# Placement of the expert-weight scans among the attention units of each batch

A Trainium2 kernel in raw Bass, reviewed for correctness before it was run.

## The reference

~~~python
import numpy as np
import jax
import jax.numpy as jnp
def _softmax(x, axis=-1):
    return jax.nn.softmax(x, axis=axis)
def _gelu(x):
    return jax.nn.gelu(x, approximate=True)
def _silu(x):
    return jax.nn.silu(x)
def _sigmoid(x):
    return jax.nn.sigmoid(x)
def _layernorm(x, axis=-1, eps=1e-05):
    m = jnp.mean(x, axis=axis, keepdims=True)
    v = jnp.var(x, axis=axis, keepdims=True)
    return (x - m) / jnp.sqrt(v + eps)
def _scatter_add(tgt, idx, src, axis=0):
    return tgt.at[idx].add(src)
def _segment_sum(src, seg, n):
    return jax.ops.segment_sum(src, seg, n)
kernel_name = 'mk_flamingo_gated_d1_seqx_r4_ee61b5'
def setup_inputs(seed: int=0):
    np.random.seed(seed)
    _w = jnp.asarray
    def _rec_inputs():
        import jax
        import jax.numpy as jnp
        _rk = jax.random.key(seed)
        x = -0.0002928 + 1 * jax.random.normal(jax.random.fold_in(_rk, 1), (4, 512, 256), jnp.float32)
        _lenS = 512 - jax.random.randint(jax.random.fold_in(_rk, 7), (4,), 0, max(1, 512 // 4) + 1, jnp.int32)
        _lenS2 = 512 - jax.random.randint(jax.random.fold_in(_rk, 8), (4,), 0, max(1, 512 // 4) + 1, jnp.int32)
        _ctx_1024P = jax.random.normal(jax.random.fold_in(_rk, 11), (4, 16, 256), jnp.float32)
        _ctx_1024c = jax.random.dirichlet(jax.random.fold_in(_rk, 511), 0.3 * jnp.ones((16,), jnp.float32), (4, 512))
        _ctx_1024t = jnp.einsum('bsk,bkd->bsd', _ctx_1024c, _ctx_1024P)
        _ctx_1024t = _ctx_1024t * jax.lax.rsqrt(jnp.mean(jnp.square(_ctx_1024t)) + 1e-12) * 0.953939
        ctx_1024 = -1.39393e-06 + 0.999914 * (_ctx_1024t + 0.3 * jax.random.normal(jax.random.fold_in(_rk, 611), (4, 512, 256), jnp.float32))
        _g = jax.random.normal(jax.random.fold_in(_rk, 9001), (2, 1), jnp.float32)
        _g = jnp.sign(_g) * jnp.maximum(jnp.abs(_g), 1.0) + (_g == 0) * 1.0
        g_xattn = _g[0]
        g_ffn = _g[1]
        return (x, ctx_1024, g_xattn, g_ffn)
    x, ctx_1024, g_xattn, g_ffn = _rec_inputs()
    def _L0_xattn_setup():
        import jax, jax.numpy as jnp
        import numpy as np
        B, T, N_EMBD, N_HEAD = (2, 512, 256, 16)
        HEAD = N_EMBD // N_HEAD
        WINDOW = 64
        key = jax.random.key(seed)
        kq, kk, kv, kw = jax.random.split(key, 4)
        q = jax.random.normal(kq, (B, T, N_EMBD), dtype=jnp.float32)
        k = jax.random.normal(kk, (B, T, N_EMBD), dtype=jnp.float32)
        v = jax.random.normal(kv, (B, T, N_EMBD), dtype=jnp.float32)
        W_proj = jax.random.normal(kw, (N_EMBD, N_EMBD), dtype=jnp.float32) * (1.0 / np.sqrt(N_EMBD))
        b_proj = jnp.zeros((N_EMBD,), dtype=jnp.float32)
        return {'q': q, 'k': k, 'v': v, 'W_proj': W_proj, 'b_proj': b_proj}
    _L0_xattn_all = _L0_xattn_setup()
    _L0_xattn_in = {k: v for k, v in _L0_xattn_all.items() if k in ('W_proj', 'b_proj')}
    del _L0_xattn_all
    def _L0_ffn_setup():
        import jax, jax.numpy as jnp
        import numpy as np
        B, T, D, I, E, K = (2, 512, 256, 512, 8, 2)
        key = jax.random.key(seed)
        ks = jax.random.split(key, 5)
        s_d = 1.0 / np.sqrt(D)
        s_i = 1.0 / np.sqrt(I)
        return {'x': jax.random.normal(ks[0], (B, T, D), dtype=jnp.float32), 'Wg': jax.random.normal(ks[1], (E, D), dtype=jnp.float32) * s_d, 'W1': jax.random.normal(ks[2], (E, I, D), dtype=jnp.float32) * s_d, 'W2': jax.random.normal(ks[3], (E, I, D), dtype=jnp.float32) * s_d, 'W3': jax.random.normal(ks[4], (E, D, I), dtype=jnp.float32) * s_i}
    _L0_ffn_all = _L0_ffn_setup()
    _L0_ffn_in = {k: v for k, v in _L0_ffn_all.items() if k in ('Wg', 'W1', 'W2', 'W3')}
    del _L0_ffn_all
    return {'x': x, 'ctx_1024': ctx_1024, 'g_xattn': g_xattn, 'g_ffn': g_ffn, 'L0_xattn_W_proj': _L0_xattn_in['W_proj'], 'L0_xattn_b_proj': _L0_xattn_in['b_proj'], 'L0_ffn_Wg': _L0_ffn_in['Wg'], 'L0_ffn_W1': _L0_ffn_in['W1'], 'L0_ffn_W2': _L0_ffn_in['W2'], 'L0_ffn_W3': _L0_ffn_in['W3']}
def reference(x, ctx_1024, g_xattn, g_ffn, L0_xattn_W_proj, L0_xattn_b_proj, L0_ffn_Wg, L0_ffn_W1, L0_ffn_W2, L0_ffn_W3):
    import jax
    import jax.numpy as jnp
    def _L0_xattn_ref(q, k, v, W_proj, b_proj):
        import jax, jax.numpy as jnp
        import numpy as np
        B, T, N_EMBD, N_HEAD = (2, 512, 256, 16)
        HEAD = N_EMBD // N_HEAD
        WINDOW = 64
        Bsz, Tlen, _ = q.shape
        qh = q.reshape(Bsz, Tlen, N_HEAD, HEAD).transpose(0, 2, 1, 3)
        kh = k.reshape(Bsz, Tlen, N_HEAD, HEAD).transpose(0, 2, 1, 3)
        vh = v.reshape(Bsz, Tlen, N_HEAD, HEAD).transpose(0, 2, 1, 3)
        scale = 1.0 / np.sqrt(HEAD)
        scores = jnp.einsum('bhqd,bhkd->bhqk', qh, kh) * scale
        idx = jnp.arange(Tlen)
        dist = jnp.abs(idx[None, :] - idx[:, None])
        scores = jnp.where(dist[None, None] > WINDOW, -jnp.inf, scores)
        attn = jax.nn.softmax(scores, axis=-1)
        y = jnp.einsum('bhqk,bhkd->bhqd', attn, vh)
        y = y.transpose(0, 2, 1, 3).reshape(Bsz, Tlen, N_EMBD)
        return y @ W_proj.T + b_proj
    def _L0_ffn_ref(x, Wg, W1, W2, W3):
        import jax, jax.numpy as jnp
        import numpy as np
        B, T, D, I, E, K = (2, 512, 256, 512, 8, 2)
        scores = jnp.einsum('btd,ed->bte', x, Wg)
        topk_scores, topk_idx = jax.lax.top_k(scores, K)
        topk_probs = jax.nn.softmax(topk_scores, axis=-1)
        h1 = jnp.einsum('btd,eid->btei', x, W1)
        h2 = jnp.einsum('btd,eid->btei', x, W2)
        h = jax.nn.silu(h1) * h2
        expert_out = jnp.einsum('btei,edi->bted', h, W3)
        gating = jnp.sum(jax.nn.one_hot(topk_idx, E, dtype=x.dtype) * topk_probs[..., None], axis=-2)
        return jnp.einsum('bte,bted->btd', gating, expert_out)
    x = x + jnp.tanh(g_xattn[0]) * _L0_xattn_ref(_layernorm(x, axis=-1), ctx_1024, ctx_1024, L0_xattn_W_proj, L0_xattn_b_proj)
    x = x + jnp.tanh(g_ffn[0]) * _L0_ffn_ref(_layernorm(x, axis=-1), L0_ffn_Wg, L0_ffn_W1, L0_ffn_W2, L0_ffn_W3)
    return x
_drawn_inputs = setup_inputs
def setup_inputs(seed=0):
    import zlib
    import numpy as np
    out = dict(_drawn_inputs(seed))
    spreads = {'L0_xattn_b_proj': (0.0, 0.1)}
    factors = {}
    for name, (base, spread) in spreads.items():
        noise = np.random.default_rng([zlib.crc32(name.encode()), seed]).standard_normal(out[name].shape)
        drawn = base * np.exp(spread * noise) if base else spread * noise
        out[name] = jnp.asarray(drawn.astype(out[name].dtype))
    for name, factor in factors.items():
        out[name] = (out[name] * factor).astype(out[name].dtype)
    return out
~~~

## The kernel before

This version passed the check below.

Parts that the change does not touch are left out, as marked.

~~~python
from contextlib import ExitStack
import numpy as np
import concourse.bass as bass
from concourse import mybir
F32 = mybir.dt.float32
BF16 = mybir.dt.bfloat16
F16 = mybir.dt.float16
U32 = mybir.dt.uint32
I32 = mybir.dt.int32
ALU = mybir.AluOpType
ACT = mybir.ActivationFunctionType
AX = mybir.AxisListType
P = 128
B, T, D = 4, 512, 256
H, HD, WINDOW = 16, 16, 64
E, FI, TOPK = 8, 512, 2
NTOK = B * T
TPB = T // P
NT = NTOK // P
DB, FB = D // P, FI // P
EPS = 1e-5
Q_SCALE = 1.0 / HD ** 0.5
QUAD = 32
BAND = QUAD + 2 * WINDOW
PARTS = 6 * HD
ROWS = PARTS + 3
GROUP = 4
NG = H // GROUP
SLOTS_OF = (((0, 1, 2), (3, 5), (4,)), ((2, 3, 4), (1, 5), (0,)))
NEG = -1e30
REGION = NTOK + P
NTILES = NTOK * TOPK // P + E - 1
SPARE = E - 1
ROW = D + 2
CHUNK = DB * FI
NCHUNKS = 3 * E
STAGES = (0, 1, 2, 0, 1, 2, 0, 1, 3, 4, 5, 6, 2, 0, 1, 3)
def stage_of(i):
    n = i - E
    before = [m for m in range(n) if STAGES[m] == STAGES[n]]
    return STAGES[n], len(before) + 1, before[-1] + E if before else (E - 1 if STAGES[n] == 2 else None)
X_SCALE = 2.0 ** 11
SPLIT_ORDER = ([(0, e) for e in range(E)] + [(w, e) for w in (1, 2) for e in range(E // 2)] +
               [(w, e) for w in (1, 2) for e in range(E // 2, E)])
SLOTS = TOPK * NTOK
C_ID, C_MS, C_MT = 0, P, P + 3 * BAND
C_UP = C_MT + 2 * P
C_ONE = C_UP + P
NCB = C_ONE + P
C_IOTA, C_REG = NCB, NCB + E
C_TILE = C_REG + E
C_DEST = C_TILE + NTILES
C_P = C_DEST + NT
NCF = C_P + 1
SHEADS = [(0, 3), (3, 3), (6, 3), (9, 3), (12, 2), (14, 2)]
NS = len(SHEADS)
P_BUFS = 3
PAIR = 2
def constants():
    c = np.zeros((P, NCF), np.float32)
    p = np.arange(P)
    c[:, C_ID:C_ID + P] = np.eye(P)
    for kind in range(3):
        ms = c[:, C_MS + kind * BAND:C_MS + (kind + 1) * BAND]
        col = np.arange(BAND)[None, :]
        q = (p % QUAD)[:, None]
        ms[(col < q) | (col > q + 2 * WINDOW)] = NEG
        key = (p // QUAD * QUAD)[:, None] - WINDOW + col
        if kind == 0:
            ms[key < 0] = NEG
        if kind == 2:
            ms[key >= P] = NEG
    col = np.arange(2 * P)[None, :]
    mt = c[:, C_MT:C_MT + 2 * P]
    mt[(col < p[:, None]) | (col > p[:, None] + 2 * WINDOW)] = NEG
    c[:, C_UP:C_UP + P] = p[:, None] < p[None, :]
    c[:, C_ONE:C_ONE + P] = 1.0
    c[:, C_IOTA:C_IOTA + E] = np.arange(E)
    c[:, C_REG:C_REG + E] = np.arange(E) * REGION
    c[:, C_TILE:C_TILE + NTILES] = np.arange(NTILES)
    c[:, C_DEST:C_DEST + NT] = TOPK * (np.arange(NT)[None, :] * P + p[:, None])
    c[:, C_P] = p
    pad = np.zeros((E + SPARE, P, ROW), np.float32)
    pad[:, :, D] = SLOTS + np.arange(E + SPARE)[:, None] * P + p[None, :]
    return c, pad
SCAN_UNIT = (5, 6, 7, 8, 9, 10, 11, 12)
PREPARE = {2: ["ln1"], 3: ["xn"], 4: ["qturn"], 13: ["kpart1"], 14: ["ksplit", "qpart1"], 15: ["qsplit"]}
def prepare(b, names):
    made = {"kpart1": ("part1", b, 0), "ksplit": ("split", b, 0), "qpart1": ("part1", b, 1), "qsplit": ("split", b, 1)}
    return [made.get(name, (name, b)) for name in names]
def schedule():
    steps = [("ln1", 0), ("part1", 0, 0), ("split", 0, 0), ("stack", 0, 0), ("xn", 0), ("vcopy", 0), ("qturn", 0),
             ("part1", 0, 1), ("split", 0, 1), ("stack", 0, 1), ("ln1", 1), ("xn", 1)]
    between = {2: [("part1", 1, 0)], 6: [("split", 1, 0), ("stack", 1, 0), ("vcopy", 1)],
               10: [("qturn", 1), ("part1", 1, 1)], 13: [("split", 1, 1), ("stack", 1, 1)]}
    for u in range(NS * TPB):
        steps += [("smax", 0, u)] + between.get(u, [])
    steps += [("mrow", 0), ("mturn", 0)]
    splits = 0
    for b in range(B):
        first, last = (1, 12) if b == 0 else (5, 13)
        taken = 0
        for v in range(4 * NG):
            due = taken
            if b + 1 < B and first <= v:
                due = min(NS * TPB, -(-NS * TPB * (v + 1 - first) // (last - first)))
            banks = [("smax", b + 1, u) for u in range(taken, due)]
            taken = due
            steps.append(("score", b, v, 0))
            if b == B - 1 and splits:
                steps.append(("wlow", splits - 1))
            steps += banks[0:1]
            steps.append(("score", b, v, 1))
            steps += banks[1:2]
            if v >= 1:
                steps.append(("pv", b, v - 1))
                if v % 4 == 0:
                    steps.append(("yout", b, v // 4 - 1))
                if v % 4 == 1 and v > 1:
                    steps.append(("yturn", b, v // 4 - 1))
                    steps.append(("ynorm", b, v // 4 - 1))
            elif b > 0:
                steps.append(("pv", b - 1, 4 * NG - 1))
                steps.append(("yout", b - 1, NG - 1))
            steps += banks[2:]
            if b > 0:
                steps += post(b - 1, v)
            if 2 <= b + 1 < B and v == 0:
                steps += [("stack", b + 1, 0), ("stack", b + 1, 1), ("vcopy", b + 1)]
            if b + 1 < B and v == last - 1:
                steps.append(("mrow", b + 1))
            if b + 1 < B and v == last:
                steps.append(("mturn", b + 1))
            if b < B - 1:
                steps += [("wscan", E * b + e) for e in range(E) if SCAN_UNIT[e] == v]
                if b == B - 2:
                    steps += {14: [("wpower",)]}.get(v, [])
            else:
                steps += {0: [("wturn",)], 1: [("wcast",)]}.get(v, [])
                if v >= 2:
                    steps.append(("whigh", splits))
                    splits += 1
            if b + 2 < B:
                steps += prepare(b + 2, PREPARE.get(v, []))
    steps.append(("pv", B - 1, 4 * NG - 1))
    steps.append(("yout", B - 1, NG - 1))
    b = B - 1
    highs, lows = iter(range(splits, NCHUNKS)), iter(range(splits - 1, NCHUNKS))
    last = [("yturn", b, NG - 1), "high", ("ynorm", b, NG - 1), ("pturn", b, 0), ("pturn", b, 1), "high", "low", "low",
            ("proj", b, 0), "high", "low", ("proj", b, 1), ("ln2", b), "high", "low", ("xn2", b), "high", ("gturn", b, 0),
            ("gturn", b, 1), "high", "low", ("gate", b, 0), ("gate", b, 1), ("top2", b, 0), ("rank", b, 0),
            ("gates", b, 0), "high", "low", ("top2", b, 1), ("rank", b, 1), ("gates", b, 1), ("send", b, 0),
            ("send", b, 1), ("table",)]
    for step in last:
        steps.append(("whigh", next(highs)) if step == "high" else ("wlow", next(lows)) if step == "low" else step)
    steps += [("whigh", i) for i in highs] + [("wlow", i) for i in lows]
    return steps
def routed(b, part):
    if b == B - 1:
        return TPB // 2 * part, TPB // 2 * (part + 1), b + part
    return 0, TPB, b
def post(b, v):
    steps = [[], [("yturn", b, NG - 1), ("ynorm", b, NG - 1)], [("pturn", b, 0)], [("proj", b, 0), ("pturn", b, 1)],
             [("proj", b, 1)], [("ln2", b)], [("xn2", b)], [("gturn", b, 0)], [("gate", b, 0)], [("gturn", b, 1)],
             [("gate", b, 1)], [("top2", b, 0)], [("rank", b, 0), ("gates", b, 0), ("send", b, 0)]]
    return steps[v] if v < len(steps) else []
def build(nc, x, ctx_in, ctx_t, g_xattn, g_ffn, wp, bp, wg, w1, w2, w3, cst, pad, ones, out, xs, yt):
    steps = schedule()
    pm_use = {}
    for step in steps:
        if step[0] in ("wturn", "wcast", "mturn", "yturn", "pturn", "proj", "gturn", "gate", "rank"):
            pm_use[step] = len(pm_use) + 1
    with ExitStack() as stack:
        def sb(name, shape, dt=F32):
            return stack.enter_context(nc.sbuf_tensor(name, shape, dt))
        def bank(name, n=1):
            return stack.enter_context(nc.psum_tensor(name, [P, 512 * n], F32))
        def sem(name):
            return stack.enter_context(nc.semaphore(name))
        CF, CB = sb("CF", [P, NCF]), sb("CB", [P, NCB], BF16)
        X = sb("X", [P, NT, D])
        C = sb("C", [P, 2, TPB, D])
        VA = sb("VA", [P, 2, TPB, H, 2 * HD])
        XN = sb("XN", [P, TPB, DB, HD, H // DB])
        PART = sb("PART", [P, 2, 3, DB, T], BF16)
        RES = sb("RES", [P, DB, T])
        QS = sb("QS", [P, 2, H, T], BF16)
        KS = sb("KS", [P, 2, H, T], BF16)
        PR = sb("PR", [P, P_BUFS, GROUP, 2 * P])
        W1S = sb("W1S", [P, 1 + E, CHUNK])
        CT = W1S[:, 0, :].rearrange("p (b t) -> p b t", b=DB)
        WRAW = W1S[:, 1:1 + E, :]
        WP, WG, BT = sb("WP", [P, DB, D]), sb("WG", [P, DB, E]), sb("BT", [P, D])
        YS = sb("YS", [P, T])
        YN = sb("YN", [P, TPB, D])
        YR = sb("YR", [P, TPB, GROUP])
        TS = sb("TS", [P, 2, DB, P])
        XR = sb("XR", [P, TPB, TOPK, ROW])
        XRH = [XR[:, :, k, 0:D].bitcast(F16) for k in range(TOPK)]
        XN2 = XN[:, :, :, :, :].rearrange("p t b c h -> p t (b c h)")
        ST1, MV = sb("ST1", [P, TPB, 6]), sb("MV", [P, B, TPB, 2])
        ST2, MV2 = sb("ST2", [P, TPB, 6]), sb("MV2", [P, TPB, 2])
        VE, RS, HALF = sb("VE", [P, 2, TPB]), sb("RS", [P, B, TPB]), sb("HALF", [P, TPB])
        VE2, RS2 = sb("VE2", [P, TPB]), sb("RS2", [P, TPB])
        GT = sb("GT", [P, 2])
        TG = sb("TG", [P, 2])
        MX, MR = sb("MX", [P, 2, TPB, H]), sb("MR", [P, TPB, H])
        MS = sb("MS", [P, TPB, 3, H], BF16)
        MT = sb("MT", [3 * H, 2, T], BF16)
        SC = sb("SC", [P, TPB, E])
        M8, I8 = sb("M8", [P, TPB, 8]), sb("I8", [P, TPB, 8], U32)
        IDF = sb("IDF", [P, TPB, TOPK])
        OH = sb("OH", [P, TOPK, TPB, E])
        PICK = sb("PICK", [P, TPB, E])
        AB, AC = sb("AB", [P, TPB, E], BF16), sb("AC", [P, TPB + 1, E], BF16)
        DF = sb("DF", [P, TPB])
        EX = sb("EX", [P, TPB])
        G2 = sb("G2", [P, TPB, TOPK])
        SLOT, HIT = sb("SLOT", [P, TPB, E]), sb("HIT", [P, TPB, E])
        POSF, POS = sb("POSF", [P, TPB, TOPK]), sb("POS", [P, TPB, TOPK], U32)
        MXW, MW = sb("MXW", [P, 3, E]), sb("MW", [P, 3])
        WE = sb("WE", [P, 3], I32)
        EM, DG = sb("EM", [3, 1]), sb("DG", [3, 3])
        WE2 = sb("WE2", [P, 3])
        UP = sb("UP", [P, 3], I32)
        DOWN = sb("DOWN", [P, 3])
        IDH = sb("IDH", [P, P], F16)
        PPOS = sb("PPOS", [1, E], I32)
        CNT, TIL, END = sb("CNT", [P, E]), sb("TIL", [P, E], I32), sb("END", [P, E])
        TILF, ONE8 = sb("TILF", [P, E]), sb("ONE8", [P, E])
        PAST, BEF = sb("PAST", [1, NTILES, E]), sb("BEF", [1, NTILES, E])
        TE, TB, TR = sb("TE", [1, NTILES]), sb("TB", [1, NTILES]), sb("TR", [1, NTILES])
        TX = sb("TX", [1, 2, NTILES], I32)
        DI = sb("DI", [P, 4], U32)
        WF = [W1S[:, :, :].rearrange("p e i -> p (e i)").bitcast(F16),
              KS[:, :, :, :].rearrange("p a h t -> p (a h t)").bitcast(F16),
              QS[:, :, :, :].rearrange("p a h t -> p (a h t)").bitcast(F16)]
        arena = VA[:, :, :, :, :].rearrange("p a t h c -> p (a t h c)")
        STAGE = [C[:, 0, :, :].rearrange("p t d -> p (t d)"), C[:, 1, :, :].rearrange("p t d -> p (t d)"),
                 W1S[:, E, :]] + [arena[:, CHUNK * i:CHUNK * (i + 1)] for i in range(4)]
        SIL = arena[:, 0:2 * FI].rearrange("p (n i) -> p n i", n=2)
        HS = arena[:, 2 * FI:4 * FI].rearrange("p (n i) -> p n i", n=2)
        HH = arena[:, 4 * FI:6 * FI].bitcast(F16).rearrange("p (n s i) -> p n s i", n=2, s=2)
        HT = arena[:, 6 * FI:8 * FI].bitcast(F16).rearrange("p (n s b t) -> p n s b t", n=2, s=2, b=FB)
        arena2 = PR[:, :, :, :].rearrange("p a h t -> p (a h t)")
        XI = arena2[:, 0:4 * ROW].rearrange("p (n r) -> p n r", n=4)
        YO = arena2[:, 4 * ROW:4 * ROW + 4 * D].rearrange("p (n d) -> p n d", n=4)
        XT = arena2[:, 4 * ROW + 4 * D:4 * ROW + 6 * D].bitcast(F16).rearrange("p (n s b t) -> p n s b t", n=2, s=2, b=DB)
        PAD = PART[:, :, :, :, :].rearrange("p s n b t -> p (s n b t)").bitcast(F32)[:, 0:E * ROW].rearrange(
            "p (e r) -> p e r", e=E)
        YC = W1S[:, 0:NT * TOPK * D // CHUNK, :].rearrange("p e i -> p (e i)").rearrange("p (t k d) -> p t k d", t=NT, k=TOPK)
        PT = [bank("PT0"), bank("PT1")]
        PS = [bank("PS0"), bank("PS1")]
        PK = [bank("PK0"), bank("PK1")]
        PY = bank("PY")
        PM = bank("PM")
        tail = {("pturn", B - 1, 0): PT[0], ("pturn", B - 1, 1): PT[1], ("proj", B - 1, 0): PS[0],
                ("proj", B - 1, 1): PS[1], ("gturn", B - 1, 0): PK[0], ("gturn", B - 1, 1): PK[1],
                ("gate", B - 1, 0): PM, ("gate", B - 1, 1): PY,
                ("rank", B - 1, 0): PT[0], ("rank", B - 1, 1): PT[1]}
        tail_ts = [TS, RES[:, :, :].rearrange("p b t -> p (b t)")[:, 0:2 * D].rearrange(
            "p (t b q) -> p t b q", t=2, b=DB)]
        def bank_of(step):
            return tail.get(step, PM)
        def ts_of(step):
            return tail_ts[step[2]] if step in tail else TS
        P1, P2 = [PT[0], PS[0]], [PT[1], PS[1]]
        PHT, PXT, PYO = PK, PM, PY
        const_in = sem("const_in")
        x_in = [sem(f"x_in{b}") for b in range(B)]
        ctx_in_ready = [sem(f"ctx_in{b}") for b in range(B)]
        small_in, pad_in, spare_out = (sem(n) for n in (
            "small_in", "pad_in", "spare_out"))
        ones_in, w_in, cb_ready = sem("ones_in"), sem("w_in"), sem("cb_ready")
        setup_done, tanh_done, bias_done = sem("setup_done"), sem("tanh_done"), sem("bias_done")
        pool_step, dve_step, act_step = sem("pool_step"), sem("dve_step"), sem("act_step")
        var_ready, rstd_ready, var2_ready, rstd2_ready = (sem(n) for n in (
            "var_ready", "rstd_ready", "var2_ready", "rstd2_ready"))
        ct_in = [sem(f"ct_in{b}") for b in range(B)]
        xn_ready, q_turned, v_ready, x_biased = sem("xn_ready"), sem("q_turned"), sem("v_ready"), sem("x_biased")
        part1_ready = [sem("k_part1_ready"), sem("q_part1_ready")]
        parts_ready = [sem("k_parts_ready"), sem("q_parts_ready")]
        stack_in = [sem("k_stack_in"), sem("q_stack_in")]
        s_ready, max_taken = sem("s_ready"), sem("max_taken")
        mrow_ready = sem("mrow_ready")
        mrow_in = [sem("mrow_in0"), sem("mrow_in1")]
# ... lines 287 to 1110 left out
_OUT = (B, T, D)
def kernel(**inputs):
# ... lines 1113 to 1138 left out
    args = {k: nc.dram_tensor(k, v.shape, mybir.dt.from_np(v.dtype), kind="ExternalInput").ap()
            for k, v in arrays.items()}
    out = nc.dram_tensor("out", (NTOK, D), F32, kind="ExternalOutput").ap()
    xs = nc.dram_tensor("xs", (E * REGION + SPARE * P, ROW), F32, kind="Internal").ap()
    yt = nc.dram_tensor("yt", (SLOTS + (E + SPARE) * P, D), F32, kind="Internal").ap()
# ... lines 1144 to 1147 left out
~~~

## The change

The kernel finds one power-of-two scale per expert weight matrix by scanning the 24 raw weight chunks while attention runs, eight chunks in each of the first three batches. `SCAN_UNIT` says which of a batch's sixteen units carries each scan. The new table spreads the scans over units 4 to 15 instead of packing them into 5 to 12, so that several fall where the row-maximum work for the next batch is finished. The scans then compete less with `smax` and the post-attention steps.

~~~diff
--- before.py
+++ after.py
@@ -82,9 +82,9 @@
     c[:, C_P] = p
     pad = np.zeros((E + SPARE, P, ROW), np.float32)
     pad[:, :, D] = SLOTS + np.arange(E + SPARE)[:, None] * P + p[None, :]
     return c, pad
-SCAN_UNIT = (5, 6, 7, 8, 9, 10, 11, 12)
+SCAN_UNIT = (4, 6, 8, 10, 12, 13, 14, 15)
 PREPARE = {2: ["ln1"], 3: ["xn"], 4: ["qturn"], 13: ["kpart1"], 14: ["ksplit", "qpart1"], 15: ["qsplit"]}
 def prepare(b, names):
     made = {"kpart1": ("part1", b, 0), "ksplit": ("split", b, 0), "qpart1": ("part1", b, 1), "qsplit": ("split", b, 1)}
     return [made.get(name, (name, b)) for name in names]
~~~

## The check

The check is the build for the chip, then a run in the instruction-level simulator with its race detector on. The run must end, and the outputs must be finite and agree with the reference within bounds. The ways it can end:

A. it passes
B. a data race: two accesses to the same memory (SBUF, PSUM or DRAM) that nothing orders, a PSUM bank conflict among them
C. a semaphore race: a wait that different increments can meet, or an increment or clear that is not ordered with a wait and can change what the wait sees
D. deadlock or hang: instructions wait on each other for ever, whether the build finds the cycle, the simulator stops, or the run times out
E. NaN or inf turns up in an output or on the way
F. wrong values: finite, but they differ from the reference by more than the check allows
G. a read of memory that was never written or still holds another tile's data, or an access out of bounds
H. the build refuses the kernel: no space, an operand or instruction that the hardware rules do not allow, or a check of the builder such as low-precision accumulation
I. the chip stops the program with an error

## The review, before the run

The edit touches only `SCAN_UNIT`. Its visible use is in `schedule()`, which emits `("wscan", E * b + e)` for the experts whose unit equals `v`. Buffers, banks and shapes stay as they were, so the question is what relied on the old positions.

**Scan against `wpower` (highest risk).** In batch `B - 2 = 2` the schedule also emits `{14: [("wpower",)]}.get(v, [])`. That 14 is a literal and did not move.
- Before: batch 2 emits scans 16 to 23 at v = 5 to 12. All 24 precede `wpower`.
- After: batch 2 emits scan 16 at v=4, 17 at 6, 18 at 8, 19 at 10, 20 at 12, 21 at 13 and 22 at 14. `wpower` follows at v=14, and scan 23 comes at v=15.

The scan list is added before `wpower` inside a unit, so scan 22 is still in time. Scan 23 is not: at `wpower` only 23 of `NCHUNKS = 24` scans have been emitted.

`MXW` is `[P, 3, E]`, one column per chunk, and `MW` is `[P, 3]`. `wpower` most plausibly reduces the first into the second, so it needs all 24 columns. The engine bodies are not shown, so the outcome depends on how that need is enforced.

1. **Both steps on one engine, counted wait.** Each scan needs a completion semaphore, because `WRAW[:, e]` is reloaded for the next matrix. The Trainium skill's VectorE page says in-order issue does not make a same-engine read after write safe, so `wpower` also needs a wait. The natural one is the scan semaphore at 24. The engine would hold at 23, with scan 23 behind the wait in its own stream. `wturn` then gets no `MW`, the PE stops in batch 3, and the run hangs.
2. **Same engine, wait on a running count.** If the wait covers only what was issued so far, as a `dve_step` counter might, `wpower` proceeds. It reads a column never written, which the simulator holds as NaN. That gives an uninitialised read.
3. **Different engines, counted wait.** `wpower` only waits one unit longer. Batch 2 has no `prepare` work, `smax` is finished by v=12, and `post` ends at v=12. A cross-engine cycle is then unlikely, and the version would pass.

Scan and reduction are the same kind of work on the same small tile, so one engine is likelier than two. A dedicated scan count is likelier than a running one, since the reload needs that count anyway.

**Reload of `WRAW[:, e]`.** Consecutive scans of one expert stay 16 units apart for every `e`, because the same table serves all three batches. Counts of the form `E*b + e + 1` remain monotone, since the table is strictly increasing. Safe.

**First scan one unit earlier.** Scan 0 moves from v=5 to v=4. Its load can only make it wait longer. Safe.

**Splits.** `("whigh", 0)` is emitted in batch 3 at v=2, after `wturn` at v=0 and `wcast` at v=1. Scan 23 at batch 2, v=15 precedes all three, so the raw chunk is not overwritten ahead of its scan. `STAGES` and `stage_of` concern split staging from chunk 8 on and do not use `SCAN_UNIT`. Safe.

**PSUM.** `pm_use` numbers steps by schedule order, and `wscan` and `wpower` are not in its list. `PM` turns are unchanged. Safe.

**Softmax pipeline.** `smax`, `mrow` and `mturn` depend on `first` and `last`, not on the scan table. Safe.

**Numerics.** With all 24 columns present the maxima, and so the scales, are the same as before. No new rounding appears.

**Least trusted place:** the fixed `14` for `wpower` against the last table entry, 15.

Chances: A 0.16, B 0.04, C 0.02, D 0.50, E 0.13, F 0.02, G 0.11, H 0.01, I 0.01.

Forecast: D.

## The result

The version deadlocked.

~~~text
DeadlockException: Deadlock detected!
simulate(): machine quiescent with 21 timeline(s) still parked — deadlock:
  core 0 I-1117: parked on SemWait { wait: SyncWait { sync_type: semaphore, id: 144, ant_name: Some("k_ready"), wait_mode: sem_ge_imm, wait_value: Some(99), wait_reg: None }, receive_overhead_ns: 8 }
  core 0 I-1119: parked on DeviceAcquire { device: Engine { engine: Activation, component: WAIT_STAGE }, role: OTHER, parts: DeviceParts { mask: 65535, mode: 0 } }
  core 0 I-1121: parked on DeviceAcquire { device: Engine { engine: Activation, component: WAIT_STAGE }, role: OTHER, parts: DeviceParts { mask: 65535, mode: 0 } }
  core 0 I-1997: parked on SemWait { wait: SyncWait { sync_type: semaphore, id: 173, ant_name: Some("w_scanned"), wait_mode: sem_ge_imm, wait_value: Some(24), wait_reg: None }, receive_overhead_ns: 7 }
  core 0 I-1999: parked on DeviceAcquire { device: Engine { engine: DVE, component: WAIT_STAGE }, role: OTHER, parts: DeviceParts { mask: 65535, mode: 0 } }
  core 0 I-2001: parked on DeviceAcquire { device: Engine { engine: DVE, component: WAIT_STAGE }, role: OTHER, parts: DeviceParts { mask: 65535, mode: 0 } }
  core 0 I-2003: parked on DeviceAcquire { device: Engine { engine: DVE, component: WAIT_STAGE }, role: OTHER, parts: DeviceParts { mask: 65535, mode: 0 } }
  core 0 I-2005: parked on DeviceAcquire { device: Engine { engine: DVE, component: WAIT_STAGE }, role: OTHER, parts: DeviceParts { mask: 65535, mode: 0 } }
  core 0 I-2007: parked on DeviceAcquire { device: Engine { engine: DVE, component: WAIT_STAGE }, role: OTHER, parts: DeviceParts { mask: 65535, mode: 0 } }
  core 0 I-2009: parked on DeviceAcquire { device: Engine { engine: DVE, component: WAIT_STAGE }, role: OTHER, parts: DeviceParts { mask: 65535, mode: 0 } }
  core 0 I-2011: parked on DeviceAcquire { device: Engine { engine: DVE, component: WAIT_STAGE }, role: OTHER, parts: DeviceParts { mask: 65535, mode: 0 } }
  core 0 I-2013: parked on DeviceAcquire { device: Engine { engine: DVE, component: WAIT_STAGE }, role: OTHER, parts: DeviceParts { mask: 65535, mode: 0 } }
  core 0 I-2019: parked on DeviceAcquire { device: Engine { engine: DVE, component: ISSUE_QUEUE }, role: OTHER, parts: DeviceParts { mask: 65535, mode: 0 } }
  core 0 I-210: parked on SemWait { wait: SyncWait { sync_type: semaphore, id: 178, ant_name: Some("w_low"), wait_mode: sem_ge_imm, wait_value: Some(8), wait_reg: None }, receive_overhead_ns: 0 }
  core 0 I-4745: parked on SemWait { wait: SyncWait { sync_type: semaphore, 
~~~

## The repair

A later version passed the same check. Against the failing version:

~~~diff
--- before.py
+++ after.py
@@ -77,19 +77,19 @@
     c[:, C_ONE:C_ONE + P] = 1.0
     c[:, C_IOTA:C_IOTA + E] = np.arange(E)
     c[:, C_REG:C_REG + E] = np.arange(E) * REGION
     c[:, C_TILE:C_TILE + NTILES] = np.arange(NTILES)
     c[:, C_DEST:C_DEST + NT] = TOPK * (np.arange(NT)[None, :] * P + p[:, None])
     c[:, C_P] = p
     pad = np.zeros((E + SPARE, P, ROW), np.float32)
     pad[:, :, D] = SLOTS + np.arange(E + SPARE)[:, None] * P + p[None, :]
     return c, pad
-SCAN_UNIT = (4, 6, 8, 10, 12, 13, 14, 15)
+SCAN_UNIT = (6, 7, 8, 9, 10, 11, 12, 13)
 PREPARE = {2: ["ln1"], 3: ["xn"], 4: ["qturn"], 13: ["kpart1"], 14: ["ksplit", "qpart1"], 15: ["qsplit"]}
 def prepare(b, names):
     made = {"kpart1": ("part1", b, 0), "ksplit": ("split", b, 0), "qpart1": ("part1", b, 1), "qsplit": ("split", b, 1)}
     return [made.get(name, (name, b)) for name in names]
 def schedule():
     steps = [("ln1", 0), ("part1", 0, 0), ("split", 0, 0), ("stack", 0, 0), ("xn", 0), ("vcopy", 0), ("qturn", 0),
              ("part1", 0, 1), ("split", 0, 1), ("stack", 0, 1), ("ln1", 1), ("xn", 1)]
     between = {2: [("part1", 1, 0)], 6: [("split", 1, 0), ("stack", 1, 0), ("vcopy", 1)],
                10: [("qturn", 1), ("part1", 1, 1)], 13: [("split", 1, 1), ("stack", 1, 1)]}
@@ -156,19 +156,19 @@
     steps += [("whigh", i) for i in highs] + [("wlow", i) for i in lows]
     return steps
 def routed(b, part):
     if b == B - 1:
         return TPB // 2 * part, TPB // 2 * (part + 1), b + part
     return 0, TPB, b
 def post(b, v):
     steps = [[], [("yturn", b, NG - 1), ("ynorm", b, NG - 1)], [("pturn", b, 0)], [("proj", b, 0), ("pturn", b, 1)],
              [("proj", b, 1)], [("ln2", b)], [("xn2", b)], [("gturn", b, 0)], [("gate", b, 0)], [("gturn", b, 1)],
-             [("gate", b, 1)], [("top2", b, 0)], [("rank", b, 0), ("gates", b, 0), ("send", b, 0)]]
+             [("gate", b, 1)], [], [("top2", b, 0)], [("rank", b, 0), ("gates", b, 0), ("send", b, 0)]]
     return steps[v] if v < len(steps) else []
 def build(nc, x, ctx_in, ctx_t, g_xattn, g_ffn, wp, bp, wg, w1, w2, w3, cst, pad, ones, out, xs, yt):
     steps = schedule()
     pm_use = {}
     for step in steps:
         if step[0] in ("wturn", "wcast", "mturn", "yturn", "pturn", "proj", "gturn", "gate", "rank"):
             pm_use[step] = len(pm_use) + 1
     with ExitStack() as stack:
         def sb(name, shape, dt=F32):
~~~

## Which parts matter

Each of these was run through the same check:

- only the part of the repair at lines 86 to 86 (from `SCAN_UNIT = (4, 6, 8, 10, 12, 13, 14, 15)`) of the failing version: passed the check
- only the part of the repair at lines 165 to 165 (from `[("gate", b, 1)], [("top2", b, 0)], [("rank", b, 0), ("gates", b, 0), `) of the failing version: deadlocked, as before

## Why

**The fault.** `SCAN_UNIT = (4, 6, 8, 10, 12, 13, 14, 15)` puts the last scan of each of the first three batches at unit 15. Another line of `schedule()` still fixes `wpower` at unit 14 of batch `B - 2`: `steps += {14: [("wpower",)]}.get(v, [])`.

Within one unit the scan list is appended before `wpower`. In batch 2 the code order is therefore scans 16 to 21 at units 4, 6, 8, 10, 12 and 13, then scan 22 and `wpower` at unit 14, then scan 23 at unit 15. Batches 0 and 1 contribute 16 scans, so 23 of `NCHUNKS = 24` scans stand before `wpower` and one stands after it. Under the old table the last scan was at unit 12, and all 24 came first.

**How the message arises.** I-1997 is parked on `w_scanned` with `wait_value: Some(24)`. The semaphore name and the value `3 * E = 24` match a wait for all scans, which is what `wpower` needs. Its body is not printed, so that match is an inference.

In code order the waiter (`wpower`, unit 14) comes first. The last thing it needs (scan 23, unit 15) comes later. Instructions I-1999 to I-2013 are parked on the `WAIT_STAGE` of `DVE`, and I-2019 on its `ISSUE_QUEUE`. This shows the Vector engine's stream blocked, with I-1997 evidently at its head. If scan 23 is in that stream, it waits behind an instruction that waits for scan 23's own increment, so the count stays at 23.

**The other parked waits.** One of them fits as a consequence. Suppose `k_ready` rises once per `score` step. Three batches give 3 × 32 = 96, and unit 0 of batch 3 gives 98. `wturn` follows at the end of that unit, and the 99th `score` comes after it. A TensorE stopped at `wturn` for want of `MW` would leave a wait for 99 unmet. The wait for `w_low` at 8 also fits, because the weight splits follow `wturn` and `wcast`. Neither semaphore's increments are printed.

**The repair.** `SCAN_UNIT = (6, 7, 8, 9, 10, 11, 12, 13)` ends at 13, one unit before the fixed 14. All 24 scans again precede `wpower` in code order. This removes the cycle itself; no wait is weakened.

The runs of parts decide it: the `SCAN_UNIT` line alone passed, and the `post` line alone deadlocked as before. The inserted `[]` in `post` only moves `top2` from unit 11 to 12, and `rank`, `gates` and `send` from 12 to 13. It has nothing to do with the fault.

A table whose last entry is 14 should also do, since the scan list precedes `wpower` within a unit. So should moving `wpower` to unit 15. Both are not run.

**Not settled.** The engine that runs `wscan` is not printed, and the tool's list is cut off. The scan may sit on the Vector engine, or on another stream that itself waits on it. In either case the result and the repair agree that scan 23 could not finish before the wait was met.

## On a chip

Yes, it would hang there too: the 24th increment stands behind the wait for 24, and no timing changes that. The Trainium skill's "Debugging Trainium Hangs" page names an unsatisfiable set of semaphore waits as a cause of kernel hangs, and its TensorE page says the Vector engine's queue is strict FIFO. That the scan runs on the Vector engine is inferred, not printed.

## The review in hindsight

The review named the fault and the right letter. The deciding step was to write out batch 2 unit by unit and compare the table's last entry with the literal: "at `wpower` only 23 of `NCHUNKS = 24` scans have been emitted." It also checked the order inside a unit, which cleared scan 22 and left scan 23 as the only one too late.

With the engine bodies left out, it set out three ways the dependence could be enforced. It chose the counted wait because the reload of the raw chunk needs a scan count anyway. The wait on `w_scanned` for 24, with the `DVE` stream parked behind it, bears out that choice.

Its prediction that "the PE stops in batch 3" at `wturn` agrees with the parked wait for `k_ready` at 99, if that semaphore counts `score` steps. No real flaw stands out.

## What to carry to other kernels

When a table that places producer steps in a schedule changes, look for every literal that places their consumer, and count the producers emitted before it in code order. A counted wait that stands ahead of an increment it needs in the same in-order stream can never be met. The count of producers can be made from the schedule generator, even when the engine bodies are out of view; how a shortfall shows itself depends on those bodies.
